# A change to a kernel

A Trainium2 kernel in raw Bass. Each change is traced through the code before it is run; then its result is given, and at the end why.

## The inputs

From the reference program:

~~~python
kernel_name = 'mk_adaln_d1_jaxref_r4_7e2388'
~~~

The reference program's inputs, by name, type and shape:

~~~text
L0_attn_query: float32 [4, 2048, 256]
L0_attn_Wq: float32 [256, 256]
L0_attn_Wk: float32 [256, 256]
L0_attn_Wv: float32 [256, 256]
L0_attn_Wo: float32 [256, 256]
L0_attn_lambda_q1: float32 [8]
L0_attn_lambda_k1: float32 [8]
L0_attn_lambda_q2: float32 [8]
L0_attn_lambda_k2: float32 [8]
L0_attn_subln_w: float32 [16]
L0_ffn_weight: float32 [256, 256]
L0_c: float32 [4, 256]
L0_wmod: float32 [256, 1536]
~~~

## The kernel

This version passes the check below. Parts that the changes do not touch are left out, as marked.

~~~python
from contextlib import ExitStack
import numpy as np
import concourse.bass as bass
from concourse import mybir
ALU = mybir.AluOpType
ACT = mybir.ActivationFunctionType
AX = mybir.AxisListType
F32 = mybir.dt.float32
BF16 = mybir.dt.bfloat16
P = 128
def wait_alone(eng, sem, value, passed):
    eng.wait_ge(sem, value)
    eng.sem_inc(passed, 1)
class Chain:
    def __init__(self, eng, sem, start, passed=None):
        self.eng, self.sem, self.start, self.count, self.passed = eng, sem, start, 0, passed
    def then(self, instruction):
        self.count += 1
        instruction.then_inc(self.sem, 1)
        self.eng.wait_ge(self.sem, self.start + self.count)
        if self.passed:
            self.eng.sem_inc(self.passed, 1)
def adaln_diff_attention(nc, x, wqT, wkT, wvT, woT, lq1, lk1, lq2, lk2, subln, wfT, cT, wmod, out):
    B, T, E = x.shape
    HD = lq1.shape[0]
    VD = 2 * HD
    NH = E // VD
    NS = 2 * NH
    NG = NS // 4
    CH = 512
    NC = T // CH
    NB = T // P
    BPC = CH // P
    EC = E // P
    PAIRS = 2
    SLOTS = 3
    PRING = 4
    LAG = 2
    VW = 32
    PARTS = 3
    UNITS = NC * NB
    BODY = 2 * UNITS
    SEGS = 2 * NC
    GP = NG // 2
# ... lines 45 to 48 left out
    BOX = NC + 1
    HEADROOM = 20.0
    MAX_SLACK = 80.0
    MAX_SIZE = 256.0
    LAMBDA_INIT = float(0.8 - 0.6 * np.exp(-0.3 * 12))
    SCALING = float(np.float32(HD ** -0.5))
# ... lines 55 to 63 stand in the diff
    v_scr = nc.dram_tensor("v_scr", [B, NG, P, NB, 2 * VW], F32, kind="Internal").ap()
    m_scr = nc.dram_tensor("m_scr", [B, PARTS, NS, T], BF16, kind="Internal").ap()
    attn_scr = nc.dram_tensor("attn_scr", [B, E, T], F32, kind="Internal").ap()
    mod_scr = nc.dram_tensor("mod_scr", [B, 6, E], F32, kind="Internal").ap()
    with ExitStack() as ctx:
        def sb(name, shape, dt=F32):
            return ctx.enter_context(nc.sbuf_tensor(name, shape, dt))
        def sem(name):
            return ctx.enter_context(nc.semaphore(name))
        ident = sb("ident", [P, P])
        ones = sb("ones", [P, P])
        neg_half = sb("neg_half", [P, 16])
        wq, wk, wv, wo, wf = (sb(f"w_{n}", [P, EC, E]) for n in ("q", "k", "v", "o", "f"))
# ... lines 77 to 86 left out
        w_low = sb("w_low", [P, EC, E])
# ... lines 88 to 94 left out
        queries = [sb(f"queries{i}", [P, PAIRS, T], BF16) for i in range(2)]
        values = [sb(f"values{i}", [P, NB, 2, VW]) for i in range(2)]
        probs = sb("probs", [P, PRING, PAIRS, 2, CH])
# ... lines 98 to 104 left out
        seg_ss = sb("seg_ss", [64, CH // 32])
# ... lines 106 to 111 left out
        a_cols = sb("a_cols", [P, 2, EC])
# ... lines 113 to 116 left out
        normed = sb("normed", [P, BPC, E])
        a_hT = sb("a_hT", [P, EC, CH])
        a_qk = sb("a_qk", [P, 4, CH])
        a_rest = sb("a_rest", [P, CH])
# ... lines 121 to 123 left out
        q_sign = sb("q_sign", [P, EC, 2, T], BF16)
        a_parts = sb("a_parts", [P, 4, PARTS, CH], BF16)
        a_v = sb("a_v", [P, NG, BPC, 2, VW])
        e_attn = sb("e_attn", [P, EC, CH])
        e_x = sb("e_x", [P, BPC, E])
        e_cols = sb("e_cols", [P, 2, EC])
        e_gate = sb("e_gate", [P, 2, E])
# ... lines 131 to 135 left out
        e_hT = sb("e_hT", [P, EC, CH])
        e_y = sb("e_y", [P, BPC, E])
        head_mask = sb("head_mask", [P, NS // EC])
        box_w = sb("box_w", [P, EC, 2, NS // EC, BOX], BF16)
        m_mean = sb("m_mean", [P, EC])
        m_size = sb("m_size", [P, 4, EC])
        m_slack = sb("m_slack", [P, NB * NS])
        m_crit = sb("m_crit", [P, 3])
# ... lines 144 to 150 stand in the diff
        pv = ps[:, 6, :]
        aux = ps[:, 7, :]
        sp_passed, pool_passed, pe_passed, dve_passed = (sem(f"{e}_passed") for e in ("sp", "pool", "pe", "dve"))
# ... lines 154 to 168 left out
        a_loaded = sem("a_loaded")
        a_var = sem("a_var")
        a_rstd_done = sem("a_rstd_done")
        a_normed = sem("a_normed")
        a_product = sem("a_product")
        a_evacuated = sem("a_evacuated")
        a_bounded = sem("a_bounded")
        a_split = sem("a_split")
# ... lines 177 to 183 stand in the diff
        e_var = sem("e_var")
        e_rstd_done = sem("e_rstd_done")
        e_normed = sem("e_normed")
        e_chain = sem("e_chain")
        e_stored = sem("e_stored")
        m_open = sem("m_open")
# ... lines 190 to 202 stand in the diff
        exp_done = sem("exp_done")
        pv_done = sem("pv_done")
        pv_read = sem("pv_read")
# ... lines 206 to 213 left out
        def _(sp):
# ... lines 215 to 218 left out
            for i, v in enumerate((lq1, lk1, lq2, lk2)):
                sp.dma_start(lam_in[:, i, :], v.rearrange("(o d) -> o d", o=1).broadcast_to([P, HD])).then_inc(small_loaded, DMA)
            sp.dma_start(subln_sb[:, :], subln.rearrange("(o d) -> o d", o=1).broadcast_to([64, VD])).then_inc(small_loaded, DMA)
            sp.wait_ge(mod_done, 1)
            sp.dma_start(mod_scr, mod_sb[:, :, :]).then_inc(mod_stored, DMA)
# ... lines 224 to 235 stand in the diff
                             a_parts[:, i, :, :]).then_inc(a_stored, DMA)
            def a_store_v(job, b, tc):
                sp.wait_ge(a_evacuated, (job + 1) * A_STEPS)
# ... lines 239 to 258 stand in the diff
                        at = 64 * half + HD * r
                        for tile, scr, part in ((queries[buf], q_scr, qp), (keys[buf], k_scr, kp)):
                            src = scr[bass.ds(b, 1), part, bass.ds(g * 4 * HD + half * 2 * HD, 2 * HD), :]
                            sp.dma_start(tile[at:at + HD, :, :], src.rearrange("o (s d) t -> d (o s) t", d=HD)).then_inc(loaded, DMA)
            def group_rows(b, g, buf):
                rows_of(b, g, buf, group_loaded[buf])
# ... lines 265 to 283 stand in the diff
                wait_alone(sp, m_flag_set, b + 1, sp_passed)
# ... lines 285 to 301 stand in the diff
                    after, before = (b + 1) % B, (b + B - 1) % B
# ... lines 303 to 308 stand in the diff
                            with sp.If(b < B - 1):
                                a_store_qk(body + NC, after, gp, 2 * (s - 1))
                                a_store_qk(body + NC, after, gp, 2 * (s - 1) + 1)
# ... lines 312 to 327 stand in the diff
                        if s == NC:
                            with sp.If(gp < GP - 1):
                                sp.wait_ge(pv_done, body * BODY + UNITS)
# ... lines 331 to 342 stand in the diff
            nc.gpsimd.memset(neg_half[:, :], -0.5).then_inc(consts_set, 1)
            nc.gpsimd.memset(ident[:, :], 0.0).then_inc(ident_set, 1)
# ... lines 345 to 359 left out
            nc.gpsimd.memset(a_v[:, :, :, :, VD:VD + 1], 1.0).then_inc(consts_set, 1)
            def a_power(job):
                pool.wait_ge(a_var, job + 1)
# ... lines 363 to 382 stand in the diff
                    ejob = (body + (B - 1) * GP) % (B * GP)
                    with pool.If(b < B - 1):
# ... lines 385 to 398 left out
        def _(act):
            act.wait_ge(small_loaded, 6 * DMA)
# ... lines 401 to 406 stand in the diff
                    act.wait_ge(scores_ready, body * (2 * BODY) + n + 1)
                    if n % PAIRS == 0 and u >= PRING:
                        act.wait_ge(pv_done, body * BODY + u - PRING + 1)
                    nc.scalar.activation(probs[:, u % PRING, n % PAIRS, :, :], slots[n % SLOTS], ACT.Exp).then_inc(exp_done, 1)
        @block.tensor
        def _(pe):
# ... lines 413 to 418 left out
            pe.wait_ge(w_sum_done, 1)
            pe.wait_ge(consts_set, 8)
# ... lines 421 to 465 stand in the diff
                    pe.wait_ge(exp_done, body * (2 * BODY) + n - SLOTS + 1)
                for half in range(2):
# ... lines 468 to 471 left out
            def weighted(body, u):
# ... lines 473 to 476 left out
                for pair in range(PAIRS):
                    for half in range(2):
                        j = 32 * (2 * pair + half)
                        last = nc.tensor.matmul(pv[j:j + VW, :], values[buf][:, blk, half, :], probs[:, u % PRING, pair, half, :],
                                                start=(blk == 0), stop=(blk == NB - 1))
# ... lines 482 to 507 stand in the diff
                            pe.wait_ge(m_reduced, (runs * NG + g) * (4 * NB) + n + 1)
                            for k in range(NC):
                                last = nc.tensor.matmul(ps[:, 4 * (n % 2) + k, :], queries[0][at:at + KQ, pair, blk * P:(blk + 1) * P],
# ... lines 511 to 521 stand in the diff
                    for u in range(BODY + LAG):
                        if u < BODY:
                            if u % UNITS == 0:
                                buf = u // UNITS
                                pe.wait_ge(group_loaded[buf], (body + 1) * (GROUP_LOADS * DMA))
                            for n in (PAIRS * u, PAIRS * u + 1):
# ... lines 528 to 535 stand in the diff
                            elif i < A_STEPS + E_STEPS:
                                with pe.If(b > 0):
# ... lines 538 to 544 stand in the diff
            link = Chain(dve, start_chain, 0)
# ... lines 546 to 573 left out
            link.then(V.tensor_tensor(wf[:, :, :], wf[:, :, :], w_low[:, :, :], ALU.subtract))
# ... lines 575 to 580 stand in the diff
                for n in range(BPC):
                    last = V.bn_stats(stats[:, n, :], src[:, n, :])
                link.then(last)
                dve.sem_inc(dve_passed, 1)
# ... lines 585 to 587 left out
                V.tensor_scalar(ve[:, :], moments[:, :, 1], EPS, None, ALU.add).then_inc(var_sem, 1)
                dve.wait_ge(rstd_sem, job + 1)
                for n in range(BPC):
# ... lines 591 to 597 stand in the diff
                wait_alone(dve, a_evacuated, job * A_STEPS + 3 + i, dve_passed)
                src, at = a_qk[:, i, :], bass.ds(tc, 1)
# ... lines 600 to 603 left out
                else:
                    V.tensor_reduce(box[:, c, 0, at], src, axis=AX.X, op=ALU.max)
                    V.tensor_reduce(box[:, c, 1, at], src, axis=AX.X, op=ALU.min)
# ... lines 607 to 634 stand in the diff
                V.tensor_tensor(dst[:, n0:n0 + 2, :], e_tmp[:, :, :], base[:, n0:n0 + 2, :], ALU.add).then_inc(e_evacuated, 1)
                wait_alone(dve, e_evacuated, job * E_STEPS + i + 1, dve_passed)
                if i == 1:
                    norm(link, e_x2, e_ve, e_rstd, e_var, e_rstd_done, job, e_normed)
            def segment(body, s):
# ... lines 640 to 660 left out
                for h in range(2):
                    q = slice(32 * h, 32 * h + 32)
                    last = V.scalar_tensor_tensor(seg_a[:, :, h * VD:(h + 1) * VD], seg_n[q, :, :], 1.0 - LAMBDA_INIT,
                                                  subln_sb[q, :].rearrange("p (o d) -> p o d", o=1).broadcast_to([32, NQ, VD]), ALU.mult, ALU.mult)
# ... lines 665 to 679 stand in the diff
                link.then(last)
# ... lines 681 to 684 left out
                last.then_inc(m_open, 1)
                for sign in range(2):
                    V.tensor_reduce(m_size[:, sign, :], box[:, :, sign, 0:NC], axis=AX.X, op=ALU.max, apply_absolute_value=True)
                link.then(V.tensor_reduce(m_size[:, 2, :], a_qabs[:, :, :], axis=AX.X, op=ALU.max))
# ... lines 689 to 704 stand in the diff
                    runs = dve.snap(exact_runs, min_val=0, max_val=B - 1)
                    with dve.Fori(0, NG) as g:
                        for n in range(4 * NB):
                            head, blk = n // NB, n % NB
# ... lines 709 to 738 stand in the diff
    from concourse.bass_utils import run_bass_kernel_spmd as _run
# ... lines 740 to 759 left out
~~~

## The check

Each version is built for the chip and then run in the instruction-level simulator with its race detector on. The run must end, and the outputs must be finite and agree with the reference within bounds. A version can fail by a data race, a semaphore race, a deadlock, NaN or inf, wrong values, a read of memory that it has not written, or a refusal by the build. The simulator fills memory that was never written with NaN and refuses most reads of bytes that still belong to an earlier tile.

## Change 1, to the kernel above

~~~diff
--- before.py
+++ after.py
@@ -55,9 +55,15 @@
     EPS = 1e-5
     A_STEPS, E_STEPS = 8, 6
     STEP_UNITS = [NB * (n // 2) + (9, 13)[n % 2] for n in range(A_STEPS + E_STEPS)]
-    S_LINKS, E_LINKS, M_LINKS = 7, 6, 14
+    M_STEPS = 8 + 1 + NC
+    M_GROUPS = {3: [0, 1, 2], 4: [3, 4, 5], 5: [6, 7, 8], 6: [9, 10, 11]}
+    M_UNITS = {NB * s + 10 + k: i for s, steps in M_GROUPS.items() for k, i in enumerate(steps)} | {NB * 6 + 14: 12}
+    S_LINKS, E_LINKS, P_LINKS = 7, 6, 4
+    M_LINKS = 2 + 4 + 8 + 1 + P_LINKS * NC
     GROUP_LOADS = 2 * 2 * len(QK_ROWS) + 2 + 1
     ROW_LOADS = 2 * 2 * len(QK_ROWS)
+    EXACT_LOADS = (NG + 1) * ROW_LOADS + 1 + 2
+    A_STORES = 4 + NG
     DMA = 16
     q_scr = nc.dram_tensor("q_scr", [B, PARTS, E, T], BF16, kind="Internal").ap()
     k_scr = nc.dram_tensor("k_scr", [B, PARTS, E, T], BF16, kind="Internal").ap()
@@ -144,7 +150,7 @@
         m_worst = sb("m_worst", [1, 1])
         m_flag = sb("m_flag", [1, 1], mybir.dt.int32)
         m_cols = sb("m_cols", [P, NB, NS])
-        m_rows = probs[0:NS, 0, :, :, :].rearrange("p a b t -> p (a b t)")
+        m_rows = w_low[0:NS, :, :].rearrange("p c f -> p (c f)")
         m_parts = wmod_sb[0:NS, :, :].rearrange("p c f -> p (c f)").bitcast(BF16).rearrange("p (i t) -> p i t", i=PARTS)
         ps = ctx.enter_context(nc.psum_tensor("ps", [P, 8, 512], F32))
         slots = [ps[:, 2 * s:2 * s + 2, :] for s in range(SLOTS)]
@@ -177,7 +183,12 @@
         a_pool_chain = sem("a_pool_chain")
         a_chain = sem("a_chain")
         a_stored = sem("a_stored")
+        a_cols_loaded = sem("a_cols_loaded")
+        a_head = sem("a_head")
+        a_rest_done = sem("a_rest_done")
+        a_middle = sem("a_middle")
         e_loaded = sem("e_loaded")
+        e_mod_loaded = sem("e_mod_loaded")
         e_open = sem("e_open")
         e_product = sem("e_product")
         e_evacuated = sem("e_evacuated")
@@ -190,13 +201,16 @@
         m_rows_loaded = sem("m_rows_loaded")
         m_scores = sem("m_scores")
         m_reduced = sem("m_reduced")
-        m_transposed = sem("m_transposed")
-        m_bounds = sem("m_bounds")
+        m_product = sem("m_product")
+        m_evacuated = sem("m_evacuated")
         m_crit_done = sem("m_crit_done")
-        m_crit_row = sem("m_crit_row")
         m_flag_set = sem("m_flag_set")
         m_chain = sem("m_chain")
         m_done = sem("m_done")
+        exact_product = sem("exact_product")
+        exact_evacuated = sem("exact_evacuated")
+        exact_chain = sem("exact_chain")
+        exact_done = sem("exact_done")
         m_stored = sem("m_stored")
         group_loaded = [sem(f"group_loaded{i}") for i in range(2)]
         scores_ready = sem("scores_ready")
@@ -224,12 +238,13 @@
             sp.wait_ge(mod_stored, DMA)
             def inside(value, most, why):
                 return nc.s_assert_within(value, 0, most, skip_runtime_bounds_check_because=why)
-            def a_loads(b, tc):
+            def a_load(b, tc):
                 sp.dma_start(a_x[:, :, :], x[bass.ds(b, 1), bass.ds(tc * CH, CH), :].rearrange("o (n p) e -> p (o n) e", p=P)).then_inc(a_loaded, DMA)
+            def a_columns(b):
                 for c in range(EC):
-                    sp.dma_start(a_cols[:, :, c], mod_scr[bass.ds(b, 1), 0:2, c * P:(c + 1) * P].rearrange("o k p -> p (o k)"), allow_slow_non_contiguous=True).then_inc(a_loaded, DMA)
+                    sp.dma_start(a_cols[:, :, c], mod_scr[bass.ds(b, 1), 0:2, c * P:(c + 1) * P].rearrange("o k p -> p (o k)"), allow_slow_non_contiguous=True).then_inc(a_cols_loaded, DMA)
             def a_store_qk(job, b, tc, i):
-                wait_alone(sp, a_split, job * 4 + i + 1, sp_passed)
+                wait_alone(sp, a_split, (job + 1) * 4 + i + 1, sp_passed)
                 dst = (q_scr, k_scr)[i // 2]
                 c = i % 2
                 sp.dma_start(dst[bass.ds(b, 1), :, c * P:(c + 1) * P, bass.ds(tc * CH, CH)].rearrange("o s p t -> p (o s) t"),
@@ -239,20 +254,20 @@
                 for g in range(NG):
                     sp.dma_start(v_scr[bass.ds(b, 1), g, :, bass.ds(tc * BPC, BPC), :].rearrange("o p n w -> p (o n) w"),
                                  a_v[:, g, :, :, :].rearrange("p n h w -> p n (h w)")).then_inc(a_stored, DMA)
-            def a_wait(job):
-                wait_alone(sp, a_stored, (job + 1) * (4 + NG) * DMA, sp_passed)
+            def a_wait(jobs):
+                wait_alone(sp, a_stored, (jobs + 1) * A_STORES * DMA, sp_passed)
             def e_loads(b, tc):
                 for c in range(EC):
                     sp.dma_start(e_attn[:, c, :], attn_scr[bass.ds(b, 1), c * P:(c + 1) * P, bass.ds(tc * CH, CH)].rearrange("o p t -> p (o t)")).then_inc(e_loaded, DMA)
                 sp.dma_start(e_x[:, :, :], x[bass.ds(b, 1), bass.ds(tc * CH, CH), :].rearrange("o (n p) e -> p (o n) e", p=P)).then_inc(e_loaded, DMA)
+            def e_modulation(b):
                 for c in range(EC):
-                    sp.dma_start(e_cols[:, :, c], mod_scr[bass.ds(b, 1), 3:5, c * P:(c + 1) * P].rearrange("o k p -> p (o k)"), allow_slow_non_contiguous=True).then_inc(e_loaded, DMA)
+                    sp.dma_start(e_cols[:, :, c], mod_scr[bass.ds(b, 1), 3:5, c * P:(c + 1) * P].rearrange("o k p -> p (o k)"), allow_slow_non_contiguous=True).then_inc(e_mod_loaded, DMA)
                 for i, kind in enumerate((2, 5)):
-                    sp.dma_start(e_gate[:, i, :], mod_scr[bass.ds(b, 1), kind, :].broadcast_to([P, E])).then_inc(e_loaded, DMA)
+                    sp.dma_start(e_gate[:, i, :], mod_scr[bass.ds(b, 1), kind, :].broadcast_to([P, E])).then_inc(e_mod_loaded, DMA)
             def e_store(job, b, tc):
                 sp.wait_ge(e_evacuated, (job + 1) * E_STEPS)
                 sp.dma_start(out[bass.ds(b, 1), bass.ds(tc * CH, CH), :].rearrange("o (n p) e -> p (o n) e", p=P), e_y[:, :, :]).then_inc(e_stored, DMA)
-                wait_alone(sp, e_stored, (job + 1) * DMA, sp_passed)
             def rows_of(b, g, buf, loaded):
                 for half in range(2):
                     for r, (qp, kp) in enumerate(QK_ROWS):
@@ -265,19 +280,33 @@
                 src = v_scr[bass.ds(b, 1), bass.ds(g, 1), :, :, :]
                 sp.dma_start(values[buf][:, :, :, :].rearrange("p n h w -> p n (h w)"),
                              src.rearrange("o u p n w -> p (o u n) w")).then_inc(group_loaded[buf], DMA)
-            def group_maxima(b, g, buf):
+            def maxima_rows(b, g, buf, loaded):
                 for half in range(2):
                     at = 64 * half + KQ
                     src = m_scr[bass.ds(b, 1), :, bass.ds(g * 4 + half * 2, 2), :]
-                    sp.dma_start(queries[buf][at:at + PARTS, :, :], src.rearrange("o i s t -> (o i) s t")).then_inc(group_loaded[buf], DMA)
+                    sp.dma_start(queries[buf][at:at + PARTS, :, :], src.rearrange("o i s t -> (o i) s t")).then_inc(loaded, DMA)
+            def group_maxima(b, g, buf):
+                maxima_rows(b, g, buf, group_loaded[buf])
+            def m_store(b, done, value, stored):
+                wait_alone(sp, done, value, sp_passed)
+                sp.dma_start(m_scr[bass.ds(b, 1), :, :, :].rearrange("o i s t -> s (o i) t"), m_parts[:, :, :]).then_inc(stored, DMA)
+            a_load(0, 0)
+            a_columns(0)
             with sp.Fori(0, NC) as tc:
-                a_loads(0, tc)
+                with sp.If(tc < NC - 1):
+                    sp.wait_ge(a_normed, tc + 1)
+                    a_load(0, inside(tc + 1, NC - 1, "inside If(tc < NC - 1)"))
+                a_wait(tc)
                 for i in range(4):
                     a_store_qk(tc, 0, tc, i)
                 a_store_v(tc, 0, tc)
-                a_wait(tc)
+            a_columns(1)
+            a_load(1, 0)
+            a_wait(NC)
             group_rows(0, 0, 0)
-            a_loads(1, 0)
+            m_store(0, m_done, 1, m_stored)
+            sp.wait_ge(m_stored, DMA)
+            group_maxima(0, 0, 0)
             exact_runs = sp.alloc_register("sp_exact_runs")
             sp.reg_mov(exact_runs, 0)
             with sp.Fori(0, B) as b:
@@ -285,17 +314,16 @@
                 exact = sp.value_load(m_flag[0:1, 0:1], min_val=0, max_val=1)
                 with sp.If(exact > 0):
                     runs = sp.snap(exact_runs, min_val=0, max_val=B - 1)
-                    wait_alone(sp, group_loaded[0], (b * GP + 1) * ((GROUP_LOADS) * DMA) - 2 * DMA, sp_passed)
+                    wait_alone(sp, group_loaded[0], (b * GP + 1) * (GROUP_LOADS * DMA), sp_passed)
                     with sp.Fori(0, NG) as g:
                         rows_of(b, g, 0, m_rows_loaded)
                         wait_alone(sp, m_scores, (runs * NG + g + 1) * (4 * NB), sp_passed)
                     rows_of(b, 0, 0, m_rows_loaded)
-                    wait_alone(sp, m_rows_loaded, (runs + 1) * ((NG + 1) * ROW_LOADS * DMA), sp_passed)
+                    m_store(b, exact_done, runs + 1, m_rows_loaded)
+                    wait_alone(sp, m_rows_loaded, (runs + 1) * (EXACT_LOADS * DMA) - 2 * DMA, sp_passed)
+                    maxima_rows(b, 0, 0, m_rows_loaded)
+                    wait_alone(sp, m_rows_loaded, (runs + 1) * (EXACT_LOADS * DMA), sp_passed)
                     sp.reg_add(exact_runs, exact_runs, 1)
-                sp.wait_ge(m_done, b + 1)
-                sp.dma_start(m_scr[bass.ds(b, 1), :, :, :].rearrange("o i s t -> s (o i) t"), m_parts[:, :, :]).then_inc(m_stored, DMA)
-                sp.wait_ge(m_stored, (b + 1) * DMA)
-                group_maxima(b, 0, 0)
                 with sp.Fori(0, GP) as gp:
                     body = b * GP + gp
                     ejob = (body + (B - 1) * GP) % (B * GP)
@@ -303,6 +331,8 @@
                     group_rows(b, gp * 2 + 1, 1)
                     group_maxima(b, gp * 2 + 1, 1)
                     with sp.If(b > 0):
+                        with sp.If(gp == 0):
+                            e_modulation(before)
                         e_loads(before, gp)
                     for s in range(SEGS):
                         if s in (1, 2):
@@ -312,16 +342,22 @@
                         if s == 3:
                             with sp.If(b < B - 1):
                                 a_store_v(body + NC, after, gp)
+                        if s == 6:
+                            with sp.If(b < B - 1):
+                                with sp.If(gp == GP - 1):
+                                    m_store(after, m_done, b + 2, m_stored)
+                                    sp.wait_ge(m_stored, (b + 2) * DMA)
+                                    group_maxima(after, 0, 0)
                         if s == 7:
                             with sp.If(b > 0):
                                 e_store(ejob, before, gp)
                             with sp.If(b < B - 1):
-                                a_wait(body + NC)
                                 with sp.If(gp < GP - 1):
-                                    a_loads(after, inside(gp + 1, NC - 1, "inside If(gp < GP - 1)"))
+                                    a_load(after, inside(gp + 1, NC - 1, "inside If(gp < GP - 1)"))
                             with sp.If(b < B - 2):
                                 with sp.If(gp == GP - 1):
-                                    a_loads((b + 2) % B, 0)
+                                    a_columns((b + 2) % B)
+                                    a_load((b + 2) % B, 0)
                         sp.wait_ge(seg_done, body * SEGS + s + 1)
                         sp.dma_start(attn_scr[bass.ds(b, 1), bass.ds((gp * 2 + s // NC) * 32, 32), (s % NC) * CH:(s % NC + 1) * CH].rearrange("o p t -> p (o t)"),
                                      seg_o[:, :]).then_inc(seg_stored, DMA)
@@ -331,12 +367,20 @@
                                 g = inside(gp * 2 + 2, NG - 1, "inside If(gp < GP - 1)")
                                 group_rows(b, g, 0)
                                 group_maxima(b, g, 0)
+                            with sp.If(b < B - 1):
+                                a_wait(body + NC + 1)
+                                with sp.If(gp == GP - 1):
+                                    sp.wait_ge(pv_done, body * BODY + UNITS)
+                                    group_rows(after, 0, 0)
                 wait_alone(sp, seg_stored, (b + 1) * (GP * SEGS * DMA), sp_passed)
-                with sp.If(b < B - 1):
-                    group_rows((b + 1) % B, 0, 0)
+            e_modulation(B - 1)
+            e_loads(B - 1, 0)
             with sp.Fori(0, NC) as tc:
-                e_loads(B - 1, tc)
+                with sp.If(tc < NC - 1):
+                    sp.wait_ge(e_evacuated, ((B - 1) * NC + tc) * E_STEPS + 2)
+                    e_loads(B - 1, inside(tc + 1, NC - 1, "inside If(tc < NC - 1)"))
                 e_store((B - 1) * NC + tc, B - 1, tc)
+            sp.wait_ge(e_stored, (B * NC + 1) * DMA)
         @block.gpsimd
         def _(pool):
             nc.gpsimd.memset(ones[:, :], 1.0).then_inc(consts_set, 1)
@@ -363,20 +407,31 @@
                 nc.gpsimd.tensor_tensor(a_rstd[:, :], a_ve[:, :], neg_half[:, 0:BPC], ALU.pow).then_inc(a_rstd_done, 1)
             def a_split_parts(job, i):
                 src = a_qk[:, i, :]
-                link = Chain(pool, a_pool_chain, job * 12 + i * 3, pool_passed)
+                link = Chain(pool, a_pool_chain, (job - NC) * 12 + i * 3, pool_passed)
                 wait_alone(pool, a_evacuated, job * A_STEPS + 3 + i, pool_passed)
+                if i == 0:
+                    wait_alone(pool, a_stored, (job + 1) * A_STORES * DMA, pool_passed)
                 link.then(nc.gpsimd.tensor_copy(a_parts[:, i, 0, :], src))
                 link.then(nc.gpsimd.tensor_tensor(a_rest[:, :], src, a_parts[:, i, 0, :], ALU.subtract))
                 link.then(nc.gpsimd.tensor_copy(a_parts[:, i, 1, :], a_rest[:, :]))
                 nc.gpsimd.tensor_tensor(a_parts[:, i, 2, :], a_rest[:, :], a_parts[:, i, 1, :], ALU.subtract).then_inc(a_split, 1)
-                wait_alone(pool, a_split, job * 4 + i + 1, pool_passed)
+                wait_alone(pool, a_split, (job + 1) * 4 + i + 1, pool_passed)
+            def a_split_with_scalar(job, i):
+                src = a_qk[:, i, :]
+                wait_alone(pool, a_head, job * 4 + i + 1, pool_passed)
+                nc.gpsimd.tensor_tensor(a_rest[:, :], src, a_parts[:, i, 0, :], ALU.subtract).then_inc(a_rest_done, 1)
+                wait_alone(pool, a_middle, job * 4 + i + 1, pool_passed)
+                nc.gpsimd.tensor_tensor(a_parts[:, i, 2, :], a_rest[:, :], a_parts[:, i, 1, :], ALU.subtract).then_inc(a_split, 1)
+                wait_alone(pool, a_split, (job + 1) * 4 + i + 1, pool_passed)
             def e_power(job):
                 pool.wait_ge(e_var, job + 1)
                 nc.gpsimd.tensor_tensor(e_rstd[:, :], e_ve[:, :], neg_half[:, 0:BPC], ALU.pow).then_inc(e_rstd_done, 1)
+            a_power(0)
             with pool.Fori(0, NC) as tc:
-                a_power(tc)
                 for i in range(4):
-                    a_split_parts(tc, i)
+                    a_split_with_scalar(tc, i)
+                with pool.If(tc < NC - 1):
+                    a_power(tc + 1)
             with pool.Fori(0, B) as b:
                 with pool.Fori(0, GP) as gp:
                     body = b * GP + gp
@@ -401,6 +456,14 @@
             nc.scalar.activation(c_exp[:, :, :], c_sb[:, :, :], ACT.Exp, scale=-1.0).then_inc(c_exp_done, 1)
             act.wait_ge(lam_sum_done, 1)
             nc.scalar.activation(lam_exp[:, :], lam_sum[:, :], ACT.Exp).then_inc(lam_exp_done, 1)
+            with act.Fori(0, NC) as tc:
+                for i in range(4):
+                    act.wait_ge(a_evacuated, tc * A_STEPS + 3 + i)
+                    if i == 0:
+                        act.wait_ge(a_stored, (tc + 1) * A_STORES * DMA)
+                    nc.scalar.activation(a_parts[:, i, 0, :], a_qk[:, i, :], ACT.Copy).then_inc(a_head, 1)
+                    act.wait_ge(a_rest_done, tc * 4 + i + 1)
+                    nc.scalar.activation(a_parts[:, i, 1, :], a_rest[:, :], ACT.Copy).then_inc(a_middle, 1)
             with act.Fori(0, B * GP) as body:
                 for n in range(2 * BODY):
                     u = n // PAIRS
@@ -421,45 +484,72 @@
             nc.tensor.matmul(ps[:, 3, 0:1], ones[:, :], w_sum[:, :], start=True, stop=True).then_inc(w_total, 1)
             pe.wait_ge(ident_set, 2)
             pe.wait_ge(setup_done, 1)
-            def transposes(src, c):
+            def transposes(src, c, bank):
                 for n in range(BPC):
-                    last = nc.tensor.transpose(aux[:, n * P:(n + 1) * P], src[:, n, c * P:(c + 1) * P], ident[:, :])
+                    last = nc.tensor.transpose(bank[:, n * P:(n + 1) * P], src[:, n, c * P:(c + 1) * P], ident[:, :])
                 return last
-            def token_products(hT, w, n0):
+            def token_products(hT, w, n0, bank):
                 for n in range(n0, n0 + 2):
                     for c in range(EC):
-                        last = nc.tensor.matmul(aux[:, (n - n0) * E:(n - n0 + 1) * E], hT[:, c, n * P:(n + 1) * P], w[:, c, :],
+                        last = nc.tensor.matmul(bank[:, (n - n0) * E:(n - n0 + 1) * E], hT[:, c, n * P:(n + 1) * P], w[:, c, :],
                                                 start=(c == 0), stop=(c == EC - 1))
                 return last
-            def a_step(job, i):
+            def a_step(job, i, banks=(aux, aux)):
+                bank = banks[i % 2]
                 if i == 0:
                     pe.wait_ge(a_normed, job + 1)
+                elif i <= 2 or banks[0] is banks[1]:
+                    pe.wait_ge(a_evacuated, job * A_STEPS + i)
                 else:
-                    pe.wait_ge(a_evacuated, job * A_STEPS + i)
+                    pe.wait_ge(a_evacuated, job * A_STEPS + i - 1)
                 if i < 2:
-                    last = transposes(normed, i)
+                    last = transposes(normed, i, bank)
                 elif i < 6:
                     w = (wq, wk)[(i - 2) // 2]
                     f = (i - 2) % 2
                     for c in range(EC):
-                        last = nc.tensor.matmul(aux, w[:, c, f * P:(f + 1) * P], a_hT[:, c, :], start=(c == 0), stop=(c == EC - 1))
+                        last = nc.tensor.matmul(bank, w[:, c, f * P:(f + 1) * P], a_hT[:, c, :], start=(c == 0), stop=(c == EC - 1))
                 else:
-                    last = token_products(a_hT, wv, (i - 6) * 2)
+                    last = token_products(a_hT, wv, (i - 6) * 2, bank)
                 last.then_inc(a_product, 1)
-            def e_step(job, i):
+            def e_step(job, i, banks=(aux, aux)):
+                bank = banks[i % 2]
+                behind = 0 if banks[0] is banks[1] else 1
                 if i == 0:
-                    pe.wait_ge(e_loaded, (job + 1) * 7 * DMA)
+                    pe.wait_ge(e_loaded, (job + 1) * 3 * DMA)
                     pe.wait_ge(e_open, job + 1)
-                else:
-                    pe.wait_ge(e_evacuated, job * E_STEPS + i)
+                elif i == 4:
+                    pe.wait_ge(e_evacuated, job * E_STEPS + 4)
+                elif i > behind:
+                    pe.wait_ge(e_evacuated, job * E_STEPS + i - behind)
                 if i < 2:
-                    last = token_products(e_attn, wo, i * 2)
+                    last = token_products(e_attn, wo, i * 2, bank)
                 elif i < 4:
                     pe.wait_ge(e_normed, job + 1)
-                    last = transposes(normed, i - 2)
+                    last = transposes(normed, i - 2, bank)
                 else:
-                    last = token_products(e_hT, wf, (i - 4) * 2)
+                    last = token_products(e_hT, wf, (i - 4) * 2, bank)
                 last.then_inc(e_product, 1)
+            def m_transposes(k):
+                for n in range(BPC):
+                    last = nc.tensor.transpose(aux[0:NS, n * P:(n + 1) * P], m_cols[:, k * BPC + n, :], ident[:, :])
+                return last
+            def m_step(m, i):
+                if i == 0:
+                    pe.wait_ge(m_open, m + 1)
+                if i < 8:
+                    for blk in (2 * i, 2 * i + 1):
+                        for c in range(EC):
+                            at = (blk % 2) * (NS * BOX) + c * (NS // EC) * BOX
+                            for sign in range(2):
+                                last = nc.tensor.matmul(aux[:, at:at + (NS // EC) * BOX], q_sign[:, c, sign, blk * P:(blk + 1) * P],
+                                                        box_w[:, c, sign, :, :].rearrange("p h k -> p (h k)"), start=(sign == 0), stop=(sign == 1))
+                elif i == 8:
+                    pe.wait_ge(m_crit_done, m + 1)
+                    last = nc.tensor.transpose(aux[0:1, 0:P], m_crit[:, 0:1], ident[:, :])
+                else:
+                    last = m_transposes(i - 9)
+                last.then_inc(m_product, 1)
             def scores(body, u, n):
                 buf, tc, blk = u // UNITS, u // NB % NC, u % NB
                 if n >= SLOTS:
@@ -482,26 +572,24 @@
                 last.then_inc(pv_done, 1)
             with pe.Fori(0, NC) as tc:
                 for i in range(A_STEPS):
-                    a_step(tc, i)
+                    a_step(tc, i, (aux, pv))
+                pe.wait_ge(a_evacuated, tc * A_STEPS + A_STEPS - 1)
+            pe.wait_ge(a_evacuated, NC * A_STEPS)
+            for i in range(M_STEPS):
+                if i > 0:
+                    pe.wait_ge(m_evacuated, i)
+                m_step(0, i)
             exact_runs = pe.alloc_register("pe_exact_runs")
             pe.reg_mov(exact_runs, 0)
             with pe.Fori(0, B) as b:
-                wait_alone(pe, m_open, b + 1, pe_passed)
-                for blk in range(NB):
-                    for c in range(EC):
-                        at = (blk % 2) * (NS * BOX) + c * (NS // EC) * BOX
-                        for sign in range(2):
-                            last = nc.tensor.matmul(ps[:, blk // 2, at:at + (NS // EC) * BOX], q_sign[:, c, sign, blk * P:(blk + 1) * P],
-                                                    box_w[:, c, sign, :, :].rearrange("p h k -> p (h k)"), start=(sign == 0), stop=(sign == 1))
-                last.then_inc(m_bounds, 1)
-                pe.wait_ge(m_crit_done, b + 1)
-                nc.tensor.transpose(ps[0:1, 0, 0:P], m_crit[:, 0:1], ident[:, :]).then_inc(m_crit_row, 1)
                 wait_alone(pe, m_flag_set, b + 1, pe_passed)
                 exact = pe.value_load(m_flag[0:1, 0:1], min_val=0, max_val=1)
                 with pe.If(exact > 0):
                     runs = pe.snap(exact_runs, min_val=0, max_val=B - 1)
+                    wait_alone(pe, m_evacuated, (b + 1) * M_STEPS, pe_passed)
+                    wait_alone(pe, pv_read, b * (GP * SEGS) + 1, pe_passed)
                     with pe.Fori(0, NG) as g:
-                        pe.wait_ge(m_rows_loaded, (runs * (NG + 1) + g + 1) * (ROW_LOADS * DMA))
+                        pe.wait_ge(m_rows_loaded, (runs * EXACT_LOADS + (g + 1) * ROW_LOADS) * DMA)
                         for n in range(4 * NB):
                             head, blk = n // NB, n % NB
                             pair, at = head // 2, 64 * (head % 2)
@@ -511,11 +599,13 @@
                                                         keys[0][at:at + KQ, pair, k * CH:(k + 1) * CH], start=True, stop=True)
                             last.then_inc(m_scores, 1)
                     wait_alone(pe, m_reduced, (runs + 1) * NG * (4 * NB) + 2, pe_passed)
+                    for k in range(NC):
+                        if k > 0:
+                            pe.wait_ge(exact_evacuated, runs * NC + k)
+                        m_transposes(k).then_inc(exact_product, 1)
+                    wait_alone(pe, exact_evacuated, (runs + 1) * NC, pe_passed)
+                    wait_alone(pe, m_rows_loaded, (runs + 1) * (EXACT_LOADS * DMA), pe_passed)
                     pe.reg_add(exact_runs, exact_runs, 1)
-                for blk in range(NB):
-                    last = nc.tensor.transpose(ps[0:NS, blk // BPC, (blk % BPC) * P:(blk % BPC + 1) * P], m_cols[:, blk, :], ident[:, :])
-                last.then_inc(m_transposed, 1)
-                wait_alone(pe, m_done, b + 1, pe_passed)
                 with pe.Fori(0, GP) as gp:
                     body = b * GP + gp
                     ejob = (body + (B - 1) * GP) % (B * GP)
@@ -528,8 +618,24 @@
                                 scores(body, u, n)
                         if u >= LAG:
                             weighted(body, u - LAG)
+                        if u in M_UNITS:
+                            i = M_UNITS[u]
+                            with pe.If(b < B - 1):
+                                with pe.If(gp == GP - 1):
+                                    if i > 0:
+                                        pe.wait_ge(m_evacuated, (b + 1) * M_STEPS + i)
+                                    if i in (0, 3):
+                                        pe.wait_ge(a_evacuated, (body + NC) * A_STEPS + (7 if i == 0 else 8))
+                                    if i in (3, 6, 9, 12):
+                                        with pe.If(b > 0):
+                                            pe.wait_ge(e_evacuated, ejob * E_STEPS + {3: 1, 6: 3, 9: 5, 12: 6}[i])
+                                    m_step(b + 1, i)
                         if u in STEP_UNITS:
                             i = STEP_UNITS.index(u)
+                            if i % 2 == 1 and i // 2 in M_GROUPS:
+                                with pe.If(b < B - 1):
+                                    with pe.If(gp == GP - 1):
+                                        pe.wait_ge(m_evacuated, (b + 1) * M_STEPS + M_GROUPS[i // 2][-1] + 1)
                             if i < A_STEPS:
                                 with pe.If(b < B - 1):
                                     a_step(body + NC, i)
@@ -538,7 +644,7 @@
                                     e_step(ejob, i - A_STEPS)
             with pe.Fori(0, NC) as tc:
                 for i in range(E_STEPS):
-                    e_step((B - 1) * NC + tc, i)
+                    e_step((B - 1) * NC + tc, i, (aux, pv))
         @block.vector
         def _(dve):
             V = nc.vector
@@ -575,6 +681,9 @@
             V.memset(e_open_t[:, :], 0.0).then_inc(pv_read, 1)
             link.then(V.memset(seg_r[:, :], 0.0))
             V.memset(seg_rc[:, :], 0.0).then_inc(m_reduced, 2)
+            V.memset(m_worst[:, :], 0.0).then_inc(a_split, 4)
+            V.memset(seg_ss[:, :], 0.0).then_inc(a_stored, A_STORES * DMA)
+            V.memset(m_size[:, 0, :], 0.0).then_inc(e_stored, DMA)
             V.memset(stats[:, 0, :], 0.0).then_inc(setup_done, 1)
             dve.wait_ge(setup_done, 1)
             def norm(link, src, ve, rstd, var_sem, rstd_sem, job, done):
@@ -591,7 +700,7 @@
                     last = V.tensor_scalar(normed[:, n, :], src[:, n, :], moments[:, n, 0:1], rstd[:, n:n + 1], ALU.subtract, ALU.mult)
                 last.then_inc(done, 1)
             def a_norm(job):
-                dve.wait_ge(a_loaded, (job + 1) * 3 * DMA)
+                dve.wait_ge(a_loaded, (job + 1) * DMA)
                 norm(Chain(dve, a_chain, job * 2), a_x, a_ve, a_rstd, a_var, a_rstd_done, job, a_normed)
             def a_bounds(job, i, tc):
                 c = i % 2
@@ -607,28 +716,39 @@
                     last = V.tensor_reduce(a_sum[:, c, at], src, axis=AX.X, op=ALU.add)
                 last.then_inc(a_bounded, 1)
                 wait_alone(dve, a_bounded, job * 4 + i + 1, dve_passed)
-            def a_evacuate(job, i, tc):
+            def a_evacuate(job, i, m, tc, banks=(aux, aux)):
+                bank = banks[i % 2]
+                if i == 0:
+                    wait_alone(dve, a_cols_loaded, (m + 1) * EC * DMA, dve_passed)
+                if 2 <= i < 6:
+                    wait_alone(dve, a_split, job * 4 + i - 1, dve_passed)
+                if i == 6:
+                    wait_alone(dve, a_stored, (job + 1) * A_STORES * DMA, dve_passed)
                 dve.wait_ge(a_product, job * A_STEPS + i + 1)
                 if i < 2:
-                    last = V.tensor_scalar(a_hT[:, i, :], aux, a_cols[:, 1, i:i + 1], a_cols[:, 0, i:i + 1], ALU.mult, ALU.add)
+                    last = V.tensor_scalar(a_hT[:, i, :], bank, a_cols[:, 1, i:i + 1], a_cols[:, 0, i:i + 1], ALU.mult, ALU.add)
                 elif i < 6:
-                    last = V.tensor_scalar(a_qk[:, i - 2, :], aux, SCALING if i < 4 else 1.0, None, ALU.mult)
+                    last = V.tensor_scalar(a_qk[:, i - 2, :], bank, SCALING if i < 4 else 1.0, None, ALU.mult)
                 else:
                     for n in range(2):
-                        last = V.tensor_copy(a_v[:, :, (i - 6) * 2 + n, :, 0:VD], aux[:, n * E:(n + 1) * E].rearrange("p (g h d) -> p g h d", g=NG, h=2))
+                        last = V.tensor_copy(a_v[:, :, (i - 6) * 2 + n, :, 0:VD], bank[:, n * E:(n + 1) * E].rearrange("p (g h d) -> p g h d", g=NG, h=2))
                 last.then_inc(a_evacuated, 1)
                 if 2 <= i < 6:
                     a_bounds(job, i - 2, tc)
-            def e_evacuate(job, i):
+            def e_evacuate(job, i, m, banks=(aux, aux)):
+                bank = banks[i % 2]
                 if i == 0:
-                    dve.wait_ge(e_loaded, (job + 1) * 7 * DMA)
+                    wait_alone(dve, e_loaded, (job + 1) * 3 * DMA, dve_passed)
+                    wait_alone(dve, e_mod_loaded, (m + 1) * 4 * DMA, dve_passed)
                     V.tensor_copy(e_open_t[:, :], e_cols[:, 0, 0:1]).then_inc(e_open, 1)
+                if i == 4:
+                    wait_alone(dve, e_stored, (job + 1) * DMA, dve_passed)
                 link = Chain(dve, e_chain, job * E_LINKS + (0, 1, 4, 4, 4, 5)[i])
                 dve.wait_ge(e_product, job * E_STEPS + i + 1)
-                two = aux.rearrange("p (n e) -> p n e", n=2)
+                two = bank.rearrange("p (n e) -> p n e", n=2)
                 n0 = (i % 2) * 2
                 if i in (2, 3):
-                    V.tensor_scalar(e_hT[:, i - 2, :], aux, e_cols[:, 1, i - 2:i - 1], e_cols[:, 0, i - 2:i - 1], ALU.mult, ALU.add).then_inc(e_evacuated, 1)
+                    V.tensor_scalar(e_hT[:, i - 2, :], bank, e_cols[:, 1, i - 2:i - 1], e_cols[:, 0, i - 2:i - 1], ALU.mult, ALU.add).then_inc(e_evacuated, 1)
                     return
                 gate, base, dst = (0, e_x, e_x2) if i < 2 else (1, e_x2, e_y)
                 link.then(V.tensor_tensor(e_tmp[:, :, :], two, e_gate[:, gate:gate + 1, :].broadcast_to([P, 2, E]), ALU.mult))
@@ -665,15 +785,9 @@
                 last.then_inc(s_chain_n, 1)
                 dve.wait_ge(s_chain_n, (body * SEGS + s) * 2 + 2)
                 V.transpose(seg_o[:, :], seg_a[:, :, :].rearrange("p c d -> p (c d)")).then_inc(seg_done, 1)
-            with dve.Fori(0, NC) as tc:
-                a_norm(tc)
-                for i in range(A_STEPS):
-                    a_evacuate(tc, i, tc)
-            exact_runs = dve.alloc_register("dve_exact_runs")
-            dve.reg_mov(exact_runs, 0)
-            with dve.Fori(0, B) as b:
-                HH = NS // EC
-                link = Chain(dve, m_chain, b * M_LINKS)
+            HH = NS // EC
+            def m_prepare(m):
+                link = Chain(dve, m_chain, m * M_LINKS, dve_passed)
                 link.then(V.tensor_reduce(m_mean[:, :], a_sum[:, :, :], axis=AX.X, op=ALU.add))
                 for sign in range(2):
                     last = V.tensor_scalar(box[:, :, sign, NC], m_mean[:, :], 1.0 / T, None, ALU.mult)
@@ -689,16 +803,49 @@
                 link.then(V.tensor_tensor(m_size[:, 3, :], m_size[:, 0, :], m_size[:, 1, :], ALU.max))
                 link.then(V.scalar_tensor_tensor(m_size[:, 0, :], m_size[:, 3, :], MAX_SLACK / MAX_SIZE, m_size[:, 2, :], ALU.mult, ALU.mult))
                 link.then(V.tensor_reduce(m_crit[:, 1:2], m_size[:, 0, :], axis=AX.X, op=ALU.max))
-                wait_alone(dve, m_bounds, b + 1, dve_passed)
-                bound = ps[:, :, 0:2 * NS * BOX].rearrange("p a (h k) -> p a h k", k=BOX)
-                cols = m_cols[:, :, :].rearrange("p (a i) h -> p a (i h)", i=2)
-                link.then(V.tensor_reduce(cols, bound[:, :, :, 0:NC], axis=AX.X, op=ALU.max))
-                link.then(V.tensor_tensor(m_slack[:, :].rearrange("p (a h) -> p a h", a=8), cols, bound[:, :, :, NC], ALU.subtract))
-                link.then(V.tensor_reduce(m_crit[:, 2:3], m_slack[:, :], axis=AX.X, op=ALU.max))
-                V.tensor_tensor(m_crit[:, 0:1], m_crit[:, 1:2], m_crit[:, 2:3], ALU.max).then_inc(m_crit_done, 1)
-                dve.wait_ge(m_crit_row, b + 1)
-                link.then(V.tensor_reduce(m_worst[:, :], ps[0:1, 0, 0:P], axis=AX.X, op=ALU.max))
-                V.tensor_scalar(m_flag[:, :], m_worst[:, :], MAX_SLACK, None, ALU.is_gt).then_inc(m_flag_set, 1)
+                return link
+            def m_evacuate(link, m, i):
+                wait_alone(dve, m_product, m * M_STEPS + i + 1, dve_passed)
+                if i < 8:
+                    bound = aux[:, 0:2 * NS * BOX].rearrange("p (h k) -> p h k", k=BOX)
+                    cols = m_cols[:, 2 * i:2 * i + 2, :].rearrange("p i h -> p (i h)")
+                    link.then(V.tensor_reduce(cols, bound[:, :, 0:NC], axis=AX.X, op=ALU.max))
+                    V.tensor_tensor(m_slack[:, i * 2 * NS:(i + 1) * 2 * NS], cols, bound[:, :, NC], ALU.subtract).then_inc(m_evacuated, 1)
+                    if i == 7:
+                        wait_alone(dve, m_evacuated, m * M_STEPS + 8, dve_passed)
+                        link.then(V.tensor_reduce(m_crit[:, 2:3], m_slack[:, :], axis=AX.X, op=ALU.max))
+                        V.tensor_tensor(m_crit[:, 0:1], m_crit[:, 1:2], m_crit[:, 2:3], ALU.max).then_inc(m_crit_done, 1)
+                elif i == 8:
+                    V.tensor_reduce(m_worst[:, :], aux[0:1, 0:P], axis=AX.X, op=ALU.max).then_inc(m_evacuated, 1)
+                    wait_alone(dve, m_evacuated, m * M_STEPS + 9, dve_passed)
+                    V.tensor_scalar(m_flag[:, :], m_worst[:, :], MAX_SLACK, None, ALU.is_gt).then_inc(m_flag_set, 1)
+                else:
+                    V.tensor_scalar(m_rows, aux[0:NS, :], -1.0, HEADROOM, ALU.mult, ALU.add).then_inc(m_evacuated, 1)
+                    wait_alone(dve, m_evacuated, m * M_STEPS + i + 1, dve_passed)
+                    maxima_parts(link, i - 9)
+                    if i == M_STEPS - 1:
+                        V.memset(m_mean[:, :], 0.0).then_inc(m_done, 1)
+            def maxima_parts(link, k):
+                at = slice(k * CH, (k + 1) * CH)
+                link.then(V.tensor_copy(m_parts[:, 0, at], m_rows))
+                link.then(V.tensor_tensor(m_rows, m_rows, m_parts[:, 0, at], ALU.subtract))
+                link.then(V.tensor_copy(m_parts[:, 1, at], m_rows))
+                link.then(V.tensor_tensor(m_parts[:, 2, at], m_rows, m_parts[:, 1, at], ALU.subtract))
+            a_norm(0)
+            with dve.Fori(0, NC) as tc:
+                for i in range(6):
+                    a_evacuate(tc, i, 0, tc, (aux, pv))
+                with dve.If(tc < NC - 1):
+                    a_norm(tc + 1)
+                for i in range(6, A_STEPS):
+                    a_evacuate(tc, i, 0, tc, (aux, pv))
+            link = m_prepare(0)
+            for i in range(M_STEPS):
+                m_evacuate(link, 0, i)
+            assert link.count == M_LINKS, link.count
+            exact_runs = dve.alloc_register("dve_exact_runs")
+            dve.reg_mov(exact_runs, 0)
+            with dve.Fori(0, B) as b:
                 wait_alone(dve, m_flag_set, b + 1, dve_passed)
                 exact = dve.value_load(m_flag[0:1, 0:1], min_val=0, max_val=1)
                 with dve.If(exact > 0):
@@ -709,30 +856,48 @@
                             shead = 2 * (head % 2) + head // 2
                             wait_alone(dve, m_scores, (runs * NG + g) * (4 * NB) + n + 1, dve_passed)
                             V.tensor_reduce(m_cols[:, blk, bass.ds(g * 4 + shead, 1)], ps[:, 4 * (n % 2):4 * (n % 2) + 4, :], axis=AX.XY, op=ALU.max).then_inc(m_reduced, 1)
+                    link = Chain(dve, exact_chain, runs * (P_LINKS * NC), dve_passed)
+                    wait_alone(dve, m_stored, (b + 1) * DMA, dve_passed)
+                    for k in range(NC):
+                        wait_alone(dve, exact_product, runs * NC + k + 1, dve_passed)
+                        V.tensor_scalar(m_rows, aux[0:NS, :], -1.0, HEADROOM, ALU.mult, ALU.add).then_inc(exact_evacuated, 1)
+                        wait_alone(dve, exact_evacuated, runs * NC + k + 1, dve_passed)
+                        maxima_parts(link, k)
+                    V.memset(m_mean[:, :], 0.0).then_inc(exact_done, 1)
+                    wait_alone(dve, exact_done, runs + 1, dve_passed)
                     dve.reg_add(exact_runs, exact_runs, 1)
-                dve.wait_ge(m_transposed, b + 1)
-                link.then(V.tensor_scalar(m_rows, ps[0:NS, 0:4, :].rearrange("p a b -> p (a b)"), -1.0, HEADROOM, ALU.mult, ALU.add))
-                link.then(V.tensor_copy(m_parts[:, 0, :], m_rows))
-                link.then(V.tensor_tensor(m_rows, m_rows, m_parts[:, 0, :], ALU.subtract))
-                link.then(V.tensor_copy(m_parts[:, 1, :], m_rows))
-                V.tensor_tensor(m_parts[:, 2, :], m_rows, m_parts[:, 1, :], ALU.subtract).then_inc(m_done, 1)
                 with dve.Fori(0, GP) as gp:
                     body = b * GP + gp
                     ejob = (body + (B - 1) * GP) % (B * GP)
                     with dve.If(b < B - 1):
                         a_norm(body + NC)
                     for s in range(SEGS):
+                        if s == 3:
+                            with dve.If(b < B - 1):
+                                with dve.If(gp == GP - 1):
+                                    link = m_prepare(b + 1)
                         for i in (2 * s, 2 * s + 1):
                             if i < A_STEPS:
                                 with dve.If(b < B - 1):
-                                    a_evacuate(body + NC, i, gp)
+                                    a_evacuate(body + NC, i, b + 1, gp)
                             elif i < A_STEPS + E_STEPS:
                                 with dve.If(b > 0):
-                                    e_evacuate(ejob, i - A_STEPS)
+                                    e_evacuate(ejob, i - A_STEPS, b - 1)
+                            if i % 2 == 0 and s in M_GROUPS:
+                                with dve.If(b < B - 1):
+                                    with dve.If(gp == GP - 1):
+                                        if s == 6:
+                                            wait_alone(dve, m_stored, (b + 1) * DMA, dve_passed)
+                                        for k in M_GROUPS[s]:
+                                            m_evacuate(link, b + 1, k)
+                            if i == 13:
+                                with dve.If(b < B - 1):
+                                    with dve.If(gp == GP - 1):
+                                        m_evacuate(link, b + 1, M_STEPS - 1)
                         segment(body, s)
             with dve.Fori(0, NC) as tc:
                 for i in range(E_STEPS):
-                    e_evacuate((B - 1) * NC + tc, i)
+                    e_evacuate((B - 1) * NC + tc, i, B - 1, (aux, pv))
 _OUTS = [((4, 2048, 256), "float32")]
 def kernel(**inputs):
     import concourse.bacc as _bacc
~~~

### Trace

**Step 1, hunks in order.**
- Constants: `M_STEPS`, `M_GROUPS`, `M_UNITS`, `M_LINKS`, `EXACT_LOADS`, `A_STORES`.
- `m_rows` moves from `probs` to `w_low`.
- New semaphores for columns, split hand-offs, maxima steps and the exact path.
- SP: loads split into `a_load`/`a_columns` and `e_loads`/`e_modulation`; maxima store moved to s == 6; next batch's rows moved to s == 4; store waits moved to consumers.
- Pool and ACT: prologue split shared over `a_parts`, `a_rest`.
- PE: two banks (`aux` = 7, `pv` = 6) in prologue and epilogue; maxima as 13 steps in bank 7.
- DVE: initial increments to `a_split`, `a_stored`, `e_stored`; `m_prepare`, `m_evacuate`, `maxima_parts`.

**Step 2, sizes.** B=4, T=2048, E=256 give NC=4, NB=16, EC=2, BPC=4. The layout fits HD=8: NS=32, NG=8, GP=4, SEGS=8, BODY=128, A_STORES=12. A bounds step takes 2·32·5 = 320 fp32 of a 512-word bank. `m_rows` is [32, 2·256] = [32, 512], matching `aux[0:NS, :]`.

**Step 3, chain count.** The old 14 less 3 bound links, 1 crit-row link and 4 part links leaves 6 in `m_prepare`. New: 6 + 8 + 1 (i == 7) + 4·4 = 31, and `M_LINKS` = 2+4+8+1+16 = 31. The build-time assert agrees.

**Step 4, prologue split.** Can `a_qk` be overwritten early? DVE waits `a_split, job * 4 + i - 1`. With the initial 4, job 0 i=2 needs 1, already present; job 1 i=2 needs 5, which is job 0's part 0 finished (Pool's increment follows `a_head` and `a_middle`). `a_rest` has one slot: ACT's read ends in `a_middle`, and Pool waits for that and then for its own `a_split` before part 1. `a_parts` of job 1 is first written by ACT after `a_stored >= 384`, all twelve stores of job 0. Pool inherits that order through `a_head`.

**Step 5, initial increments.** Could a DMA add to `a_stored` before DVE's 192? SP stores follow `a_wait(0)` >= 192, so no. Each later job's stores follow SP's wait for the previous total, so a threshold cannot be met by a mixture. `e_stored`: DVE waits (job+1)·16 at i == 4, before the `e_evacuated` that releases that job's store; the last wait is 17·16. The Trainium skill, DMA: Bandwidth & Descriptors, wants a DMA semaphore dedicated and zero at its first DMA use; here it is 192 and 16. The printed lines keep the arithmetic in multiples of 16 and ordered, so no wrong count follows from them; this remains a build risk.

**Step 6, prologue deadlock.** SP at tc=0 waits `a_normed` 1, loads job 1, then stores job 0. DVE does evacuations 0..5, then `a_norm(1)`, which needs Pool's `a_power(1)` after the four splits of job 0. Those need only `a_evacuated` 3..6 and `a_stored` 192. At tc=1 they need job 0's stores, whose V part needs `a_evacuated` 8, already reached. At tc=3 the conditional load and norm are skipped on SP, Pool and DVE alike. It terminates.

**Step 7, two banks.** Prologue step i >= 3 waits for step i−2's evacuation. Step 0 of the next job reuses bank 7 after the loop-end wait tc·8+7; step 1 waits job·8+1, past the old step 7. `a_hT` is complete at step 2 through count 2, and is rewritten only after DVE evacuated step 7. Epilogue: step 1 has no wait of its own, but step 0's `e_open` comes from DVE after the previous job's step 5, or the last segment, had been read from bank 6. Steps 2, 3, 4, 5 wait 1, 2, 4, 4. Each bank is free when written, so the collision warned of in the Trainium skill, PSUM — Partial Sum Buffer, does not arise.

**Step 8, maxima in the body, gp = 3.** PE order: u=57 a6; 58–60 m0–2; 61 a7; 73 e0; 74–76 m3–5; 77 e1; 89 e2; 90–92 m6–8; 93 e3; 105 e4; 106–108 m9–11; 109 e5; 110 m12. DVE order: a6, m0–2, a7, then e0, m3–5, e1, and so on, ending e5, m12. The orders match. Bank 7: m0 waits `a_evacuated` +7; a7 waits `m_evacuated` +3; m3 waits a +8 and e +1; e1 waits m +6; m12 waits e +6. e0 is covered by `e_open`, issued after a7's read. The next body's a0 waits `a_normed`, produced after m12's read. At b=0 there are no E steps, and those waits are skipped under the same condition.

**Step 9, can DVE starve PE?** m2 is at u=60, where weighted unit 58 belongs to segment 3 and needs segment 2's `pv` read, which DVE did before s=3. m12 at 110 weighs unit 108, segment 6. `m_open` comes from `m_prepare` before a6. No cycle.

**Step 10, SP moves.** At s=4, gp=3, `a_wait(body + NC + 1)` covers stores issued through s=3, so next-batch rows are in DRAM; `pv_done` body·128+64 frees buffer 0. At s=6 `m_done` b+2 comes before segment 6 on DVE, needing nothing SP has yet to issue; `m_stored` reaches (b+2)·16 before `group_maxima`. `group_loaded[0]` still gets `GROUP_LOADS` per body. DVE's m9 waits `m_stored` (b+1)·16 before rewriting `m_parts`.

**Step 11, loads.** `a_cols` for m=2 is issued at b=0, gp=3, s=7, after all batch-1 evacuations; DVE wants 3·32. `e_cols` and `e_gate` reload only at gp == 0, after the preceding `e_store` saw six evacuations. The epilogue reload of `e_attn` and `e_x` waits for evacuation 2, past both readers.

**Step 12, flag and exact path.** `m_flag` for b+1 is written at s=5 of gp=3. SP read the old flag before issuing stores DVE has since waited on; PE read it before the products DVE consumed. The exact path counts 9·ROW_LOADS+1+2 loads, and PE waits for the whole sum; it waits `m_evacuated` and `pv_read` before writing all banks.

**Step 13, new operands.** ACT copies fp32 to bf16 within SBUF. `m_evacuate` takes one PSUM input with `cols` in SBUF. `m_rows` and `m_parts` both start at partition 0. `w_low`'s last printed reader is the setup subtraction on DVE, waited on by its link; other setup lines are left out.

**Step 14, weighing.** No fault was met. The riskiest new access is the maxima steps sharing bank 7 with A and E steps; the `m_evacuated`, `a_evacuated` and `e_evacuated` waits before each `m_step` and odd step close it. The preloaded DMA semaphores leave some doubt. The forecast is that the version passes.

Verdict before the run: it passes the check (chance of passing: 76 in 100).

### Result

The version passed the check.

## Why change 1 passed

A near version deadlocked:

~~~text
DeadlockException: Deadlock detected!
simulate(): machine quiescent with 24 timeline(s) still parked — deadlock:
  Core 0: DVE waits for PE, PE waits for DVE.
  The program has branches, so an instruction said to be still to come may never run.
  Core 0: DVE is stuck at I-8102 (TensorTensor, kernel.py:754): e_product (Sem137) is 0 and must be >= 1. PE I-4916 (Matmult, kernel.py:494) would add 1, but comes 3 instructions after I-4913, where PE is stuck; 11 more instructions would add to it.
  Core 0: PE is stuck at I-4913 (Matmult, kernel.py:494): e_open (Sem136) is 0 and must be >= 1. DVE I-8390 (TensorCopy, kernel.py:745) would add 1, but comes 136 instructions after
~~~

From that version to this one:

~~~diff
--- before.py
+++ after.py
@@ -741,7 +741,7 @@
                     wait_alone(dve, e_loaded, (job + 1) * 3 * DMA, dve_passed)
                     wait_alone(dve, e_mod_loaded, (m + 1) * 4 * DMA, dve_passed)
+                    V.tensor_copy(e_open_t[:, :], e_cols[:, 0, 0:1]).then_inc(e_open, 1)
                 if i == 4:
                     wait_alone(dve, e_stored, (job + 1) * DMA, dve_passed)
-                    V.tensor_copy(e_open_t[:, :], e_cols[:, 0, 0:1]).then_inc(e_open, 1)
                 link = Chain(dve, e_chain, job * E_LINKS + (0, 1, 4, 4, 4, 5)[i])
                 dve.wait_ge(e_product, job * E_STEPS + i + 1)
~~~

The hand-off that could most easily have closed a loop is the start of each E job. On PE, `e_step` at `i == 0` does `pe.wait_ge(e_open, job + 1)` before its products. On DVE, `e_evacuate` at `i == 0` needs `e_product` `job * E_STEPS + 1`, which only those products give. The version passes because DVE issues `V.tensor_copy(e_open_t[:, :], e_cols[:, 0, 0:1]).then_inc(e_open, 1)` right after its two load waits, ahead of `dve.wait_ge(e_product, ...)`. So DVE's permission never depends on the answer.

The near version moved that copy under `if i == 4:`. For job 0 (b=1, gp=0: ejob = (4 + 12) % 16 = 0) DVE then waits for `e_product` 1 at I-8102, while PE waits at I-4913 for `e_open` 1. The increment, I-8390, lies later in DVE's own stream, as the message says. Neither engine can move.

The rule comes from the code and the message: an increment that lets a producer begin must precede the wait for that producer's result on the same in-order engine. The `e_open` lines are unchanged by the change. Two waits that it adds point backward in the same way: `i == 4` waits for `e_stored` of earlier jobs, and `m_product` comes from PE steps in the same order as DVE's `m_evacuate` calls.

The trace in hindsight. The forecast was right. Step 8 fixed the PE and DVE orders and step 9 looked for a cycle; both hold on recount: units 57 to 61, 73 to 77, 89 to 93, 105 to 110. Steps 7 and 8 name `e_open` as what frees a bank, but no step checks that its increment precedes DVE's `e_product` wait, the one point the near version breaks. One step is inexact: step 11 says that `e_cols` and `e_gate` reload only at gp == 0, but `e_modulation(B - 1)` also reloads them before the epilogue; the last body's `e_store` wait covers that reload too. Step 13 rested partly on left-out setup lines for `w_low`. The pass settles step 5's doubt that the build would refuse semaphores started by DVE; the Trainium skill's page on DMA still asks for 0 at first DMA use, and no chip run shows it.

To carry over. When waits and increments are regrouped by step in a two-engine hand-off, check on each engine that the increment which opens the other's work comes before the wait for that work's result.
